# Project stage: q, v and routing columns leave PSUM through VectorE with a separate bias add; bias matmul narrowed

A Trainium2 kernel in raw Bass, reviewed for correctness before it was run.

## The reference

~~~python
import numpy as np
import jax
import jax.numpy as jnp
def _softmax(x, axis=-1):
    return jax.nn.softmax(x, axis=axis)
def _gelu(x):
    return jax.nn.gelu(x, approximate=True)
def _silu(x):
    return jax.nn.silu(x)
def _sigmoid(x):
    return jax.nn.sigmoid(x)
def _layernorm(x, axis=-1, eps=1e-05):
    m = jnp.mean(x, axis=axis, keepdims=True)
    v = jnp.var(x, axis=axis, keepdims=True)
    return (x - m) / jnp.sqrt(v + eps)
def _scatter_add(tgt, idx, src, axis=0):
    return tgt.at[idx].add(src)
def _segment_sum(src, seg, n):
    return jax.ops.segment_sum(src, seg, n)
kernel_name = 'mk_prb_d1_jaxref_r8_7efaf9'
def setup_inputs(seed: int=0):
    np.random.seed(seed)
    _w = jnp.asarray
    def _L0_attn_setup():
        import jax, jax.numpy as jnp
        import numpy as np
        import math
        N_HEADS = 16
        FACTOR = 5
        key = jax.random.key(seed)
        ks = jax.random.split(key, 9)
        B, T, D = (2, 256, 128)
        s = D ** (-0.5)
        return {'x': jax.random.normal(ks[0], (B, T, D), dtype=jnp.float32), 'Wq': jax.random.normal(ks[1], (D, D), dtype=jnp.float32) * s, 'bq': jnp.zeros((D,), dtype=jnp.float32), 'Wk': jax.random.normal(ks[2], (D, D), dtype=jnp.float32) * s, 'bk': jnp.zeros((D,), dtype=jnp.float32), 'Wv': jax.random.normal(ks[3], (D, D), dtype=jnp.float32) * s, 'bv': jnp.zeros((D,), dtype=jnp.float32), 'Wo': jax.random.normal(ks[4], (D, D), dtype=jnp.float32) * s, 'bo': jnp.zeros((D,), dtype=jnp.float32)}
    _L0_attn_in = _L0_attn_setup()
    def _L0_ffn_setup():
        import jax, jax.numpy as jnp
        import numpy as np
        import math
        MAX_NORM = 0.95
        CURVATURE = 1.0
        TOP_K = 2
        EPS = 1e-07
        def _project_to_ball(x):
            norm = jnp.clip(jnp.linalg.norm(x, axis=-1, keepdims=True), EPS, None)
            scale = jnp.where(norm > MAX_NORM, MAX_NORM / norm, jnp.ones_like(norm))
            return x * scale
        key = jax.random.key(seed)
        ks = jax.random.split(key, 8)
        B, N, D, E, F = (2, 256, 128, 8, 512)
        x = jax.random.normal(ks[0], (B, N, D), dtype=jnp.float32)
        c = jax.random.normal(ks[1], (E, D), dtype=jnp.float32)
        centroids = c / jnp.linalg.norm(c, axis=-1, keepdims=True) * 0.5
        Wp = jax.random.normal(ks[2], (D, D), dtype=jnp.float32) * 0.02
        bp = jnp.zeros((D,), dtype=jnp.float32)
        W1 = jax.random.normal(ks[3], (E, D, F), dtype=jnp.float32) * 0.02
        b1 = jnp.zeros((E, F), dtype=jnp.float32)
        W2 = jax.random.normal(ks[4], (E, F, D), dtype=jnp.float32) * 0.02
        b2 = jnp.zeros((E, D), dtype=jnp.float32)
        return {'x': x, 'centroids': centroids, 'Wp': Wp, 'bp': bp, 'W1': W1, 'b1': b1, 'W2': W2, 'b2': b2}
    _L0_ffn_in = _L0_ffn_setup()
    _d = {'L0_attn_x': _L0_attn_in['x'], 'L0_attn_Wq': _L0_attn_in['Wq'], 'L0_attn_bq': _L0_attn_in['bq'], 'L0_attn_Wk': _L0_attn_in['Wk'], 'L0_attn_bk': _L0_attn_in['bk'], 'L0_attn_Wv': _L0_attn_in['Wv'], 'L0_attn_bv': _L0_attn_in['bv'], 'L0_attn_Wo': _L0_attn_in['Wo'], 'L0_attn_bo': _L0_attn_in['bo'], 'L0_ffn_centroids': _L0_ffn_in['centroids'], 'L0_ffn_Wp': _L0_ffn_in['Wp'], 'L0_ffn_bp': _L0_ffn_in['bp'], 'L0_ffn_W1': _L0_ffn_in['W1'], 'L0_ffn_b1': _L0_ffn_in['b1'], 'L0_ffn_W2': _L0_ffn_in['W2'], 'L0_ffn_b2': _L0_ffn_in['b2']}
    _x0 = _d['L0_attn_x']
    _d['L0_attn_x'] = jax.random.normal(jax.random.fold_in(jax.random.key(seed), 1), (32, 256, 128), dtype=_x0.dtype)
    del _x0
    return _d
def reference(L0_attn_x, L0_attn_Wq, L0_attn_bq, L0_attn_Wk, L0_attn_bk, L0_attn_Wv, L0_attn_bv, L0_attn_Wo, L0_attn_bo, L0_ffn_centroids, L0_ffn_Wp, L0_ffn_bp, L0_ffn_W1, L0_ffn_b1, L0_ffn_W2, L0_ffn_b2):
    def _L0_attn_ref(x, Wq, bq, Wk, bk, Wv, bv, Wo, bo):
        import jax, jax.numpy as jnp
        import numpy as np
        import math
        N_HEADS = 16
        FACTOR = 5
        B, T, D = x.shape
        H = N_HEADS
        Hd = D // H
        scale = Hd ** (-0.5)
        def proj(W, b):
            return (x @ W + b).reshape(B, T, H, Hd).transpose(0, 2, 1, 3)
        q = proj(Wq, bq)
        k = proj(Wk, bk)
        v = proj(Wv, bv)
        q_norm = jnp.sum(jnp.abs(q), axis=-1)
        u = min(int(FACTOR * math.log(T)), T)
        _, index = jax.lax.top_k(q_norm, u)
        scores = jnp.einsum('bhqd,bhkd->bhqk', q, k) * scale
        causal = jnp.tril(jnp.ones((T, T), dtype=bool))
        scores = jnp.where(causal, scores, -jnp.inf)
        sel_scores = jnp.take_along_axis(scores, index[..., None], axis=2)
        sel_attn = jax.nn.softmax(sel_scores, axis=-1)
        sel_out = jnp.einsum('bhut,bhtd->bhud', sel_attn, v)
        attn_output = jnp.zeros_like(q)
        bI = jnp.arange(B)[:, None, None]
        hI = jnp.arange(H)[None, :, None]
        attn_output = attn_output.at[bI, hI, index].set(sel_out)
        out = attn_output.transpose(0, 2, 1, 3).reshape(B, T, D)
        return out @ Wo + bo
    def _L0_ffn_ref(x, centroids, Wp, bp, W1, b1, W2, b2):
        import jax, jax.numpy as jnp
        import numpy as np
        import math
        MAX_NORM = 0.95
        CURVATURE = 1.0
        TOP_K = 2
        EPS = 1e-07
        def _project_to_ball(x):
            norm = jnp.clip(jnp.linalg.norm(x, axis=-1, keepdims=True), EPS, None)
            scale = jnp.where(norm > MAX_NORM, MAX_NORM / norm, jnp.ones_like(norm))
            return x * scale
        B, N, D = x.shape
        E = centroids.shape[0]
        x_hyper = _project_to_ball(x @ Wp + bp)
        c_proj = _project_to_ball(centroids)
        x_norm_sq = jnp.sum(x_hyper * x_hyper, axis=-1)
        c_norm_sq = jnp.sum(c_proj * c_proj, axis=-1)
        x_norm_sq = jnp.clip(x_norm_sq, None, 0.99)
        c_norm_sq = jnp.clip(c_norm_sq, None, 0.99)
        dot = jnp.einsum('bnd,ed->bne', x_hyper, c_proj)
        diff_sq = jnp.maximum(x_norm_sq[..., None] + c_norm_sq - 2.0 * dot, 0.0)
        denom = (1.0 - x_norm_sq)[..., None] * (1.0 - c_norm_sq) + EPS
        arg = jnp.clip(1.0 + 2.0 * diff_sq / denom, 1.0 + EPS, None)
        dist = jnp.arccosh(arg)
        routing_logits = -dist / math.sqrt(CURVATURE)
        top_v, top_i = jax.lax.top_k(routing_logits, TOP_K)
        top_w = jax.nn.softmax(top_v, axis=-1)
        comb = jnp.sum(jax.nn.one_hot(top_i, E, dtype=x.dtype) * top_w[..., None], axis=2)
        h = jax.nn.gelu(jnp.einsum('bnd,edf->bnef', x, W1) + b1, approximate=False)
        y = jnp.einsum('bnef,efd->bned', h, W2) + b2
        out = jnp.einsum('bne,bned->bnd', comb, y)
        return out
    x = L0_attn_x
    xn = _layernorm(x, axis=-1)
    x = x + _L0_attn_ref(xn, L0_attn_Wq, L0_attn_bq, L0_attn_Wk, L0_attn_bk, L0_attn_Wv, L0_attn_bv, L0_attn_Wo, L0_attn_bo) + _L0_ffn_ref(xn, L0_ffn_centroids, L0_ffn_Wp, L0_ffn_bp, L0_ffn_W1, L0_ffn_b1, L0_ffn_W2, L0_ffn_b2)
    return x
_drawn_inputs = setup_inputs
def setup_inputs(seed=0):
    import zlib
    import numpy as np
    out = dict(_drawn_inputs(seed))
    spreads = {'L0_attn_bq': (0.0, 0.1),
     'L0_attn_bk': (0.0, 0.8),
     'L0_attn_bv': (0.0, 0.1),
     'L0_attn_bo': (0.0, 0.1),
     'L0_ffn_bp': (0.0, 0.1),
     'L0_ffn_b1': (0.0, 0.451),
     'L0_ffn_b2': (0.0, 0.1)}
    factors = {}
    for name, (base, spread) in spreads.items():
        noise = np.random.default_rng([zlib.crc32(name.encode()), seed]).standard_normal(out[name].shape)
        drawn = base * np.exp(spread * noise) if base else spread * noise
        out[name] = jnp.asarray(drawn.astype(out[name].dtype))
    for name, factor in factors.items():
        out[name] = (out[name] * factor).astype(out[name].dtype)
    return out
~~~

## The kernel before

This version passed the check below.

Parts that the change does not touch are left out, as marked.

~~~python
import concourse.bass as bass
from concourse import mybir
from contextlib import ExitStack
import math
F32 = mybir.dt.float32
F32R = mybir.dt.float32r
BF16 = mybir.dt.bfloat16
I32 = mybir.dt.int32
U32 = mybir.dt.uint32
ALU = mybir.AluOpType
ACT = mybir.ActivationFunctionType
AX = mybir.AxisListType
P = 128
B, T, D = 32, 256, 128
H, HD = 16, 8
TOP_Q = min(int(5 * math.log(T)), T)
E, F = 8, 512
LN_EPS, EPS, MAX_NORM, MAX_SQ = 1e-5, 1e-7, 0.95, 0.99
TC = T // P
NT = B * TC
NTOK = B * T
HG = 4
NG = H // HG
SL = HG * TOP_Q
NS = H * TOP_Q
GB = P // H
QB = B // GB
FC = F // P
SPANS = ((0, 9), (9, 19), (19, B))
SN = SPANS[-1][0] * TC
TILE = 256
FULL = NTOK // TILE
LT = FULL + E - 1
LIST = LT * TILE
BW = D + 2
AW = BW + D
NOWHERE = 1 << 20
B_INITS = tuple((5 * n, min(5 * n + 5, LT)) for n in range(8))
A_INITS = tuple((3 * n, 3 * n + 3) for n in range(4))
A_LATE = tuple((12 + 5 * n, min(17 + 5 * n, LT)) for n in range(6))
SCALE = HD ** -0.5
BC = 8
WM = 4 * F + BC
WSLOTS = 3
SLOT_TILES = LT // WSLOTS
assert LT % WSLOTS == 0
BIG = 1e30
TINY = 1e-30
G0 = 2 * D
X0 = G0 + E
NP = X0 + D
KEEP = X0
BO0 = NP
NBR = NP + D
NB1 = E * (FC + 1)
assert B == E * FC
class Chain:
    def __init__(self, eng, sem):
        self.eng, self.sem, self.n = eng, sem, 0
    def __call__(self, ins):
        self.n += 1
        ins.then_inc(self.sem, 1)
        self.eng.wait_ge(self.sem, self.n)
class Nth:
    def __init__(self, it, off, size, count):
# ... lines 66 to 70 left out
    @property
    def exists(self):
        return not self.known or 0 <= self.n < self.count
    def mod(self, m):
# ... lines 75 to 82 left out
class Space:
    def __init__(self, nc, stack, stage):
        self.nc, self.stack, self.stage = nc, stack, stage
    def sb(self, name, shape, dt=F32):
        return self.stack.enter_context(self.nc.sbuf_tensor(f"{self.stage}_{name}", shape, dt))
    def ps(self, name, shape, dt=F32):
        return self.stack.enter_context(self.nc.psum_tensor(f"{self.stage}_{name}", shape, dt))
    def sem(self, name):
        return self.stack.enter_context(self.nc.semaphore(f"{self.stage}_{name}"))
def ds(start, size):
    return bass.ds(start, size)
def prepare(nc, k, early, a):
    with ExitStack() as stack:
# ... lines 96 to 116 left out
        cn_ready, cscale_ready, cproj_ready = s.sem("cn_ready"), s.sem("cscale_ready"), s.sem("cproj_ready")
        tposed, t_copied, products, parts_ready, parts_moved = (s.sem(n) for n in (
            "tposed", "t_copied", "products", "parts_ready", "parts_moved"))
        block = stack.enter_context(nc.Block())
        loads = [
            (cent[:, :], a["centroids"]), (k.w_proj[:, X0:NP], a["Wp"]), (k.w_proj[:, 0:D], a["Wq"]),
            (k.w_proj[:, D:2 * D], a["Wv"]), (k.wk[:, :], a["Wk"]), (k.wo[:, :], a["Wo"]),
            (bias_rows[NB1:NB1 + 1, :], a["bk"].rearrange("(o d) -> o d", o=1)),
            (bias_rows[NB1 + 1:NB1 + 2, :], a["bp"].rearrange("(o d) -> o d", o=1)),
            (row[:, 0:D], a["bq"].rearrange("(o d) -> o d", o=1)),
            (row[:, D:2 * D], a["bv"].rearrange("(o d) -> o d", o=1)),
            (row[:, X0:NP], a["bp"].rearrange("(o d) -> o d", o=1)),
            (row[:, BO0:NBR], a["bo"].rearrange("(o d) -> o d", o=1)),
        ]
# ... lines 131 to 133 left out
        def _(sp):
# ... lines 135 to 140 left out
            for j in range(3):
                sp.dma_start(k.bias3[j:j + 1, :], parts[:, j, :]).then_inc(parts_moved, 16)
            sp.wait_ge(parts_moved, 48)
        @block.gpsimd
        def _(g):
# ... lines 146 to 154 left out
            g.memset(k.later[:, :], -BIG)
            g.memset(k.ones_bf[:, :], 1.0)
            g.iota(ramp_i[:, :], pattern=[[1, T]], base=0, channel_multiplier=0)
            g.iota(k.expert_id[:, :], pattern=[[1, E]], base=0, channel_multiplier=0,
                   allow_small_or_imprecise_dtypes=True)
            g.iota(k.tile_start[:, :], pattern=[[TILE, LT]], base=0, channel_multiplier=0,
                   allow_small_or_imprecise_dtypes=True)
            g.iota(k.meta[:, :, 1, 0], pattern=[[P, NT]], base=0, channel_multiplier=1,
                   allow_small_or_imprecise_dtypes=True)
            g.iota(k.token_in_batch[:, :], pattern=[[P, TC]], base=0, channel_multiplier=1,
                   allow_small_or_imprecise_dtypes=True)
            for unused in (k.unused_a, k.unused_b):
                g.memset(unused[:, :, 0:D], 0.0)
# ... lines 168 to 186 left out
        def _(v):
# ... lines 188 to 202 left out
            v.wait_ge(products, 1)
            v.tensor_copy(k.w_proj[:, G0:X0], ps_m[:, 0, :])
            v.tensor_scalar(k.cent_sq[:, :], ps_m[:, 1, :], MAX_SQ, None, ALU.min)
            chain(v.tensor_copy(row[:, G0:X0], ps_m[0:1, 2, :]))
            chain(v.tensor_copy(parts[:, 0, :], row[:, :]))
            chain(v.tensor_tensor(rest[:, :], row[:, :], parts[:, 0, :], ALU.subtract))
# ... lines 209 to 215 left out
        def _(pe):
            pe.wait_ge(consts, 1)
            pe.wait_ge(loaded, 16 * len(loads))
            pe.wait_ge(cproj_ready, 1)
            pe.transpose(ps_wt[:, :], k.w_proj[:, X0:NP], k.ident[:, :])
            pe.transpose(ps_b[:, :], bias_rows[:, :], k.ident[0:NB1 + 2, 0:NB1 + 2])
            pe.transpose(ps_ct[:, :], cent_sq[:, :], k.ident[0:E, 0:E]).then_inc(tposed, 1)
            pe.wait_ge(t_copied, 1)
            pe.matmul(ps_m[:, 0, :], wp_t[:, :], c_t[:, :], start=True, stop=True)
            pe.matmul(ps_m[:, 1, :], ones_f[:, :], c_tsq[:, :], start=True, stop=True)
            pe.matmul(ps_m[0:1, 2, :], k.b_cols[:, 1:2], c_t[:, :], start=True, stop=True).then_inc(products, 1)
class Early:
    def __init__(self, nc, s, a):
        self.x_in = s.sb("x_in", [P, 2, 2, TC, D])
        self.x_loaded = [s.sem(f"x_loaded{i}") for i in range(2)]
        self.x_d = a["x"].rearrange("(w b) (c p) d -> p w (b c) d", p=P, b=2)
    def load(self, eng, pair):
        i = pair.mod(2)
        eng.dma_start(self.x_in[:, i, :, :, :].rearrange("p b c d -> p (b c) d"),
                      self.x_d[:, ds(pair.n, 1), :, :].rearrange("p w c d -> p (w c) d")).then_inc(self.x_loaded[i], 16)
class Ahead:
    RX, RB, READY = 4, 6, 2
    def __init__(self, nc, k, s, a):
        self.idx_row = s.sb("idx_row", [P, 2, NS])
        self.x_in = s.sb("x_again", [P, self.RX, TC, D])
        self.row_b = s.sb("row_b", [P, self.RB, TC, BW])
        self.idx_loaded = [s.sem(f"idx_loaded{i}") for i in range(2)]
        self.x_loaded = [s.sem(f"x_loaded{i}") for i in range(self.RX)]
        self.b_loaded = [s.sem(f"b_loaded{i}") for i in range(self.RB)]
        self.x_d = a["x"].rearrange("b (c p) d -> p b c d", p=P)
        self.xn_d = k.xn_dram[:, :].rearrange("(b c p) d -> p b c d", p=P, c=TC)
        self.idx_d = k.idx_dram[:, :].rearrange("(b h) r -> b (h r)", h=H)
    def load_idx(self, eng, b):
        eng.dma_start(self.idx_row[:, b % 2, :], self.idx_d[b:b + 1, :].to_broadcast([P, NS])
                      ).then_inc(self.idx_loaded[b % 2], 16)
    def load_x(self, eng, b):
        eng.dma_start(self.x_in[:, b % self.RX, :, :], self.x_d[:, b:b + 1, :, :].rearrange("p b c d -> p (b c) d")
                      ).then_inc(self.x_loaded[b % self.RX], 16)
    def load_b(self, eng, b):
        eng.dma_start(self.row_b[:, b % self.RB, :, 0:D], self.xn_d[:, b:b + 1, :, :].rearrange("p b c d -> p (b c) d")
                      ).then_inc(self.b_loaded[b % self.RB], 16)
def project(nc, k, early, ahead, a):
    XR = 4
    RANKS, CHOICES, LAG = 11, 14, 5
    GN = max(e - b for b, e in SPANS) * TC
    with ExitStack() as stack:
        s = Space(nc, stack, "project")
        xn = s.sb("xn", [P, XR, TC, D])
        xn_t = s.sb("xn_t", [P, 2, T])
        stats = s.sb("stats", [P, 2, TC, 6])
        mv = s.sb("mv", [P, XR, TC, 2])
        squares = s.sb("squares", [P, B + LAG, 2, TC])
        roots = s.sb("roots", [P, B + LAG, 2, TC])
        shift = s.sb("shift", [P, XR, TC])
        minus_mean = s.sb("minus_mean", [P, XR, TC])
        sq = s.sb("sq", [P, 2, TC, D])
        w_raw = s.sb("w_raw", [P, 2, 2, 2 * P])
        w_split = s.sb("w_split", [P, 2, 2, 2, 2 * P], F32R)
        q_norm = s.sb("q_norm", [P, TC, B, H])
        norm_sq = s.sb("norm_sq", [P, NT])
        qn_t = s.sb("qn_t", [P, 2, T])
        top8 = s.sb("top8", [P, 8])
        idx_u = s.sb("idx_u", [P, QB, 32], U32)
        idx_f = s.sb("idx_f", [P, QB, TOP_Q])
        idx_rows = s.sb("idx_rows", [P, SL])
        xs = s.sb("xs", [P, GN])
        xs2 = s.sb("xs2", [P, GN])
        xsq = s.sb("xsq", [P, GN])
# ... lines 284 to 293 left out
        hot = s.sb("hot", [P, 2, NT, E], BF16)
        spot = s.sb("spot", [P, 2, E, NT])
        run = s.sb("run", [P, 2, E, NT])
        own_spot = run
        steps_up = s.sb("steps_up", [P, 2, E, NT])
        zeros = s.sb("zeros", [P, E])
        total = s.sb("total", [P, 2, E])
        tiles_i = s.sb("tiles_i", [P, 2, E], I32)
        tiles_f = s.sb("tiles_f", [P, 2, E])
        ends = s.sb("ends", [P, 2, E])
        ps_xt = s.ps("ps_xt", [P, 2, T])
        ps_pr = [s.ps(f"ps_pr{i}", [P, TC, 512]) for i in range(2)]
        ps_k = [s.ps(f"ps_k{i}", [P, T]) for i in range(2)]
        ps_late = s.ps("ps_late", [P, 512])
        ps_qn, ps_idx = ps_late[:, 0:T], ps_late[:, T:T + P]
        ps_rank, ps_cnt = [ps_pr[j][:, 0, :] for j in range(2)], [ps_pr[j][:, 1, :] for j in range(2)]
        xn_stored, w_loaded, w_stored = ([s.sem(f"{n}{i}") for i in range(2)] for n in ("xn_stored", "w_loaded", "w_stored"))
        (bias_stored, w_hi_made, w_made, stats_made, aggregated, var_ready, rstd_ready, xn_made, x_tposed, xt_copied,
         projected, kept) = (s.sem(n) for n in (
            "bias_stored", "w_hi_made", "w_made", "stats_made", "aggregated", "var_ready", "rstd_ready", "xn_made",
            "x_tposed", "xt_copied", "projected", "kept"))
        (shift_made, squared, summed, qn_tposed, qn_copied, topped, idx_stored, idx_loaded, idx_tposed, measured, chosen, ranked,
         place_links, rad_links, rad_made, root_made) = (s.sem(n) for n in (
            "shift_made", "squared", "summed", "qn_tposed", "qn_copied", "topped", "idx_stored", "idx_loaded", "idx_tposed", "measured", "chosen",
            "ranked", "place_links", "rad_links", "rad_made", "root_made"))
        block = stack.enter_context(nc.Block())
        x_in, x_loaded = early.x_in, early.x_loaded
        xn_d = k.xn_dram[:, :].rearrange("(w c p) d -> p w c d", p=P, c=2 * TC)
        w1_d = a["W1"].rearrange("e d (u c f) -> d e u c f", u=2, c=2)
        w2_d = a["W2"].rearrange("e (u c f) d -> f e u c d", u=2, c=2)
        ws_d = k.w_dram[:, 0:4 * F].rearrange("(e p) (q u f) -> p e q u f", p=P, q=4, u=2)
        idx_of = k.idx_dram[:, :].rearrange("(g p) r -> p g r", p=P)
        idx_quads = k.idx_dram[:, :].rearrange("(n j) r -> n (j r)", j=HG)
        assert B // 2 == E * 2 and FC == 4
        first, last_batch = Nth(0, 0, B, B), Nth(0, B - 1, B, B)
        def pair_of(b):
            return Nth(0, b.off // 2, B // 2, B // 2)
        def batches(step):
            for off in range(B):
# ... lines 333 to 340 left out
        def init_tiles(eng, list_d, tile, t0, t1, inited):
            eng.dma_start(list_d[t0 * TILE:t1 * TILE, :].rearrange("(t p h) c -> p t (h c)", p=P, h=2),
                          tile.unsqueeze(1).to_broadcast([P, t1 - t0, tile.shape[1]])).then_inc(inited, 16)
        def over_experts(ap):
            return ap.unsqueeze(2).to_broadcast([P, ap.shape[1], E])
        def over_tokens(ap, n):
            return ap.unsqueeze(1).to_broadcast([P, n, E])
        @block.sync
        def _(sp):
# ... lines 350 to 369 left out
            def step(w):
                i = w.mod(2)
                sp.wait_ge(xn_made, w.upto(each=2))
                sp.dma_start(xn_d[:, ds(w.n, 1), :, :].rearrange("p w c d -> p (w c) d"),
                             xn[:, 2 * i:2 * i + 2, :, :].rearrange("p b c d -> p (b c) d")).then_inc(xn_stored[i], 16)
                if w.plus(2).exists:
                    early.load(sp, w.plus(2))
                if w.after(1):
                    store_w(w.plus(-1))
                if w.plus(1).exists:
                    load_w(w.plus(1))
                for n, (t0, t1) in enumerate(B_INITS):
# ... lines 382 to 393 left out
            for off in range(B // 2):
                step(Nth(0, off, B // 2, B // 2))
            store_w(pair_of(last_batch))
            store_idx(2)
            load_idx(2)
# ... lines 399 to 414 left out
        def _(g_):
# ... lines 416 to 431 left out
            def measure(g, part):
# ... lines 433 to 447 left out
                if part == 3:
                    link(g_.tensor_tensor(prod[:, 0:n, :], k.qvg[:, own(g), G0:X0], over_experts(xs2[:, 0:n]), ALU.mult))
                    link(g_.tensor_tensor(diff[:, i, 0:n, :], diff[:, i, 0:n, :], prod[:, 0:n, :], ALU.add))
                if part == 4:
# ... lines 452 to 485 left out
        def _(v):
            def moments(b, between, after):
                i, x = b.mod(2), b.mod(XR)
                if b.after(XR):
                    v.wait_ge(xn_made, b.upto(lag=XR))
                v.wait_ge(x_loaded[x // 2], pair_of(b).upto(each=16, ring=2))
                for c in range(TC):
                    last = v.bn_stats(stats[:, i, c, :], x_in[:, x // 2, x % 2, c, :])
                last.then_inc(stats_made, 1)
                between()
                v.wait_ge(stats_made, b.upto())
                for c in range(TC):
                    last = v.bn_aggr(mv[:, x, c, :], stats[:, i, c, :])
                last.then_inc(aggregated, 1)
                after()
                v.wait_ge(aggregated, b.upto())
                v.tensor_scalar(minus_mean[:, x, :], mv[:, x, :, 0], -1.0, None, ALU.mult)
                v.tensor_scalar(squares[:, b.n, 0, :], mv[:, x, :, 1], LN_EPS, None, ALU.add).then_inc(var_ready, 1)
            def sums(b):
                v.wait_ge(kept, b.upto())
                v.tensor_scalar(squares[:, b.n + LAG, 1, :], norm_sq[:, b.n * TC:(b.n + 1) * TC], EPS * EPS, None, ALU.max
                                ).then_inc(squared, 1)
                v.tensor_reduce(q_norm[:, :, ds(b.n, 1), :].rearrange("p c b h -> p (c b) h"),
                                k.q_of(b).rearrange("p c (h d) -> p c h d", d=HD), AX.X, ALU.add, apply_absolute_value=True
                                ).then_inc(summed, 1)
            def rank(g, n):
                i, r = g % 2, n // 3 * 8
                if n == 0:
                    v.wait_ge(qn_copied, g + 1)
                if g + n:
                    v.wait_ge(topped, g * (RANKS + 1) + n)
                if n % 3 == 0:
                    v.max(top8[:, :], qn_t[:, i, :]).then_inc(topped, 1)
                elif n % 3 == 1:
                    v.max_index(idx_u[:, g, r:r + 8], top8[:, :], qn_t[:, i, :]).then_inc(topped, 1)
                else:
                    v.match_replace(qn_t[:, i, :], top8[:, :], qn_t[:, i, :], -1.0).then_inc(topped, 1)
                if n == RANKS - 1:
                    v.wait_ge(topped, g * (RANKS + 1) + RANKS)
# ... lines 525 to 539 left out
                    last = v.tensor_scalar(d, d, 1.0, 1.0 + EPS, ALU.add, ALU.max)
                elif m == 0:
                    last = v.tensor_reduce(k.arg[:, j, sl], d, AX.X, ALU.min)
                elif m == 1:
                    last = v.tensor_tensor(c, d, over_experts(k.arg[:, j, sl]), ALU.is_equal)
                elif m == 2:
                    last = v.scalar_tensor_tensor(c, c, -float(E), over_tokens(k.expert_id[:, :], w), ALU.mult, ALU.add)
                elif m == 3:
                    last = v.tensor_reduce(best[:, 0:w], c, AX.X, ALU.min)
                elif m == 4:
                    last = v.tensor_tensor(hot[:, j, sl, :], c, over_experts(best[:, 0:w]), ALU.is_equal)
                else:
                    last = v.scalar_tensor_tensor(d, hot[:, 0, sl, :], BIG, d, ALU.mult, ALU.add)
                last.then_inc(chosen, 1)
            def nothing():
                pass
            for j in range(3):
                moments(first.plus(j), nothing, nothing)
            def step(b):
                g, at = phase(b, 11)
                ranks = {1: (0, 1), 2: (2, 3), 3: (4, 5), 4: (6, 7), 5: (8, 9, 10)}.get(at + 1, ()) if g >= 0 else ()
                h, choices = 0, ()
                for span, (_, b1) in enumerate(SPANS):
                    when, each = b.n - b1 - 8, 2 if span == 0 else 3
                    if 0 <= when and when * each < CHOICES:
                        h, choices = span, tuple(range(when * each, min(CHOICES, (when + 1) * each)))
                def rank_one():
                    for n in ranks[0:1]:
                        rank(g, n)
                def rank_more():
                    for n in ranks[1:]:
                        rank(g, n)
                if b.plus(3).exists:
                    moments(b.plus(3), rank_one, rank_more)
                else:
                    rank_one()
                    rank_more()
                for n in choices[0:1]:
                    choose(h, n)
                if b.plus(-2).exists:
                    sums(b.plus(-2))
                for n in choices[1:]:
                    choose(h, n)
            batches(step)
            sums(last_batch.plus(-1))
            sums(last_batch)
            v.memset(zeros[:, :], 0.0)
            v.memset(steps_up[:, :, :, :], 0.0)
            rad_chain = Chain(v, rad_links)
            def radicand(n0, n1):
                own_n = slice(n0, n1)
                v.tensor_scalar(k.rad[:, :, own_n], k.arg[:, :, own_n], -1.0, None, ALU.add)
                rad_chain(v.tensor_scalar(a_plus[:, :, own_n], k.arg[:, :, own_n], 1.0, None, ALU.add))
                v.tensor_tensor(k.rad[:, :, own_n], k.rad[:, :, own_n], a_plus[:, :, own_n], ALU.mult).then_inc(rad_made, 1)
            last_span = len(SPANS) - 1
            v.wait_ge(chosen, last_span * CHOICES)
            radicand(0, SN)
            for n in range(RANKS):
                rank(QB - 1, n)
            for n in range(CHOICES):
                choose(last_span, n)
            v.wait_ge(chosen, (last_span + 1) * CHOICES)
            radicand(SN, NT)
# ... lines 603 to 636 left out
        @block.tensor
        def _(pe):
            def turn(b):
                i = b.mod(2)
                pe.wait_ge(xn_made, b.upto())
                if b.after(1):
                    pe.wait_ge(xt_copied, b.upto(lag=1))
                for c in range(TC):
                    last = pe.transpose(ps_xt[:, i, c * P:(c + 1) * P], xn[:, b.mod(XR), c, :], k.ident[:, :])
                last.then_inc(x_tposed, 1)
            def turn_sums(g):
                pe.wait_ge(summed, (g + 1) * GB)
                if g:
                    pe.wait_ge(qn_copied, g)
                for c in range(TC):
                    last = pe.transpose(ps_qn[:, c * P:(c + 1) * P],
                                        q_norm[:, c, g * GB:(g + 1) * GB, :].rearrange("p b h -> p (b h)"), k.ident[:, :])
                last.then_inc(qn_tposed, 1)
            turn(first)
            def step(b):
                i = b.mod(2)
                if b.plus(1).exists:
                    turn(b.plus(1))
                g, at = phase(b, 10)
                if g >= 0 and at == 0:
                    turn_sums(g)
                pe.wait_ge(xt_copied, b.upto())
                if b.after(2):
                    pe.wait_ge(kept, b.upto(lag=2))
                for c in range(TC):
                    pe.matmul(ps_pr[i][:, c, 0:NP], k.ones_bf[0:3, :], k.bias3[:, 0:NP], start=True, stop=False)
                    pe.matmul(ps_pr[i][:, c, 0:NP], xn_t[:, i, c * P:(c + 1) * P], k.w_proj[:, :], start=False, stop=True)
                pe.matmul(ps_k[i][:, :], k.wk[:, :], xn_t[:, i, :], start=True, stop=True).then_inc(projected, 1)
            batches(step)
            turn_sums(QB - 1)
            pe.wait_ge(kept, B)
            for spans, columns in ((len(SPANS) - 1, slice(0, SN)), (len(SPANS), slice(SN, NT))):
                pe.wait_ge(chosen, spans * CHOICES)
                for j in range(2):
                    mask = hot[:, j, columns, :].rearrange("p n e -> p e n")
                    pe.matmul(ps_rank[j].rearrange("p (e n) -> p e n", e=E)[:, :, columns], k.minus_rest[:, :], mask,
                              start=True, stop=True)
                    last = pe.matmul(ps_cnt[j].rearrange("p (e n) -> p e n", e=E)[:, :, columns], k.ones_bf[:, :], mask,
                                     start=True, stop=True)
            last.then_inc(ranked, 1)
            pe.wait_ge(idx_loaded, 16 * QB)
            pe.transpose(ps_idx[0:SL, :], idx_rows[:, :], k.ident[:, :]).then_inc(idx_tposed, 1)
        @block.scalar
        def _(act):
            def copy_xt(b):
                i = b.mod(2)
                act.wait_ge(x_tposed, b.upto())
                if b.after(2):
                    act.wait_ge(projected, b.upto(lag=2))
                act.activation(xn_t[:, i, :], ps_xt[:, i, :], ACT.Copy).then_inc(xt_copied, 1)
            def copy_sums(g):
                act.wait_ge(qn_tposed, g + 1)
                if g >= 2:
                    act.wait_ge(topped, (g - 1) * (RANKS + 1))
                act.activation(qn_t[:, g % 2, :], ps_qn, ACT.Copy).then_inc(qn_copied, 1)
            def norm(b):
                x = b.mod(XR)
                if b.after(XR):
                    act.wait_ge(xn_stored[x // 2], pair_of(b).upto(lag=2, each=16, ring=2))
                    act.wait_ge(x_tposed, b.upto(lag=XR))
                act.wait_ge(shift_made, b.upto())
                for c in range(TC):
# ... lines 704 to 707 left out
            norm(first.plus(1))
            copy_xt(first)
            def step(b):
                i = b.mod(2)
                if b.plus(1).exists:
                    copy_xt(b.plus(1))
                if b.plus(2).exists:
                    norm(b.plus(2))
                g, at = phase(b, 10)
                if g >= 0 and at == 0:
                    copy_sums(g)
                if i == 0:
                    w = pair_of(b)
                    act.wait_ge(w_loaded[w.mod(2)], w.upto(each=32, ring=2))
                    if w.after(2):
                        act.wait_ge(w_stored[w.mod(2)], w.upto(lag=2, each=16, ring=2))
                    act.activation(w_split[:, w.mod(2), :, 0, :], w_raw[:, w.mod(2), :, :], ACT.Copy).then_inc(w_hi_made, 1)
                act.wait_ge(projected, b.upto())
                act.activation(k.qvg[:, ds(b.n * TC, TC), :], ps_pr[i][:, :, 0:KEEP], ACT.Copy)
                act.activation(k.k_t[:, ds(b.n * T, T)], ps_k[i][:, :], ACT.Identity, bias=k.b_cols[:, 0:1])
                for c in range(TC):
                    last = act.activation(sq[:, i, c, :], ps_pr[i][:, c, X0:NP], ACT.Square,
                                          accum_out=norm_sq[:, ds(b.n * TC + c, 1)])
                last.then_inc(kept, 1)
            batches(step)
            copy_sums(QB - 1)
            for t0, t1 in A_LATE:
                init_tiles(act, k.rows_a_dram, a_unused, t0, t1, k.a_inited)
            act.wait_ge(rad_made, 2)
            act.activation(k.root[:, :, SN:NT], k.rad[:, :, SN:NT], ACT.Sqrt)
class Slots:
    def __init__(self, nc, k, s):
        self.k = k
        self.w = s.sb("w", [P, WSLOTS, WM], F32R)
        self.w_d = k.w_dram[:, :].rearrange("(e p) m -> p e m", p=P)
        self.w1_loaded, self.w2_loaded = ([s.sem(f"{n}{i}") for i in range(WSLOTS)] for n in ("w1_loaded", "w2_loaded"))
    def load_up(self, eng, i, e):
        eng.dma_start(self.w[:, i, 0:2 * F].bitcast(F32), self.w_d[:, ds(e, 1), 0:2 * F].rearrange("p e m -> p (e m)")
                      ).then_inc(self.w1_loaded[i], 16)
    def load_down(self, eng, i, e):
        eng.dma_start(self.w[:, i, 2 * F:WM].bitcast(F32), self.w_d[:, ds(e, 1), 2 * F:WM].rearrange("p e m -> p (e m)")
                      ).then_inc(self.w2_loaded[i], 16)
    def load_first(self, eng, i):
# ... lines 751 to 753 left out
def attend(nc, k, slots, ahead):
    RX, RA, RB, LEAD = ahead.RX, 5, ahead.RB, 5
    with ExitStack() as stack:
# ... lines 757 to 783 left out
        ps_at, ps_out = ps_end[:, 0:T], ps_end[:, T:2 * T]
        a_loaded, a_sent = ([s.sem(f"{n}{i}") for i in range(RA)] for n in ("a_loaded", "a_sent"))
        b_sent = [s.sem(f"b_sent{i}") for i in range(RB)]
        (pick_made, q_gathered, q_masked, scored, maxed, exped, p_tposed,
         p_copied, valued, o_masked, o_turned, sel_made, placed, at_copied, out_made, based, back_made,
         inverted, a_meta, b_meta, weights_made, tables_made, tile_links, apart_made, back_too) = (s.sem(n) for n in (
            "pick_made", "q_gathered", "q_masked", "scored", "maxed",
            "exped", "p_tposed", "p_copied", "valued", "o_masked", "o_turned", "sel_made", "placed", "at_copied",
            "out_made", "based", "back_made", "inverted", "a_meta", "b_meta", "weights_made", "tables_made", "tile_links", "apart_made",
            "back_too"))
        block = stack.enter_context(nc.Block())
        first, last_batch = Nth(0, 0, B, B), Nth(0, B - 1, B, B)
        def batches(step):
            for off in range(B):
                step(Nth(0, off, B, B))
        def v_of(b, c, g):
            n = b.n * TC + c
            return k.qvg[:, n:n + 1, D + 32 * g:D + 32 * (g + 1)].rearrange("p o d -> p (o d)")
        def hot_of(b, c, g):
            halves = pick[:, b.mod(2), c, g * SL:(g + 1) * SL].bitcast(BF16)
            return halves.rearrange("p (s w) -> p s w", w=2)[:, :, 1]
        @block.sync
        def _(sp):
# ... lines 807 to 814 left out
            def load_a(b):
                i = b.n % RA
                if b.after(RA):
                    sp.wait_ge(a_sent[i], 32 * (b.n // RA))
                sp.dma_start(row_a[:, i, :, 0:D], ahead.xn_d[:, ds(b.n, 1), :, :].rearrange("p b c d -> p (b c) d")
                             ).then_inc(a_loaded[i], 16)
            def load_b(b):
# ... lines 822 to 825 left out
            def init_partial(e):
                partial_d = k.partial_dram[:, :].rearrange("(t p h) d -> t p (h d)", p=P, h=2)
                t = sp.value_load(k.last_tile[:, 1, e:e + 1], min_val=0, max_val=LT - 1)
                sp.dma_start(partial_d[ds(t, 1), :, :].rearrange("t p c -> (t p) c"), k.zero_rows).then_inc(k.partial_inited, 16)
            for n in range(2):
                load_a(first.plus(n))
                load_idx(first.plus(2 + n))
            def step(b):
                if b.plus(4).exists:
                    load_idx(b.plus(4))
                if b.plus(2).exists:
                    load_x(b.plus(2))
                    load_a(b.plus(2))
                if b.n > 0 and b.plus(LEAD).exists:
                    load_b(b.plus(LEAD))
                if 8 <= b.n < 8 + E:
# ... lines 842 to 847 left out
        def _(g):
# ... lines 849 to 865 left out
            def step(b):
                if b.n == LEAD:
                    g.wait_ge(k.a_inited, 16 * (len(A_INITS) + len(A_LATE)))
                scatter_b(b)
                if b.plus(-LEAD).exists:
                    scatter_a(b.plus(-LEAD))
            batches(step)
# ... lines 873 to 880 left out
        def _(v):
# ... lines 882 to 897 left out
            def maxes(b):
# ... lines 899 to 902 left out
                for half in range(2):
                    v.tensor_reduce(minus_max[:, i, 2 * half:2 * half + 2], ps_s[:, 2 * half:2 * half + 2, :], AX.X, ALU.max,
                                    negate=True).then_inc(maxed, 1)
            def mask_o(b):
                i = b.mod(2)
# ... lines 908 to 919 left out
            def normalise(b):
# ... lines 921 to 925 left out
                v.tensor_tensor(sel[:, i, :].rearrange("p (g w) -> p g w", g=NG), ps_o2.rearrange("p (g w) -> p g w", g=NG),
                                rden[:, i, :].unsqueeze(2).to_broadcast([SL, NG, HG * HD]), ALU.mult).then_inc(sel_made, 1)
            def base(b):
                i = b.n % RA
# ... lines 930 to 1017 left out
        def _(act):
# ... lines 1019 to 1039 left out
            def attention(b):
                act.wait_ge(placed, b.upto())
                if b.after(2):
                    act.wait_ge(out_made, b.upto(lag=2))
                act.activation(at[:, b.mod(2), :], ps_at, ACT.Copy).then_inc(at_copied, 1)
            def turned(b, half):
                i = b.mod(2)
                act.wait_ge(p_tposed, b.upto(each=2, part=half))
                if half == 0 and b.after(2):
                    act.wait_ge(valued, b.upto(lag=2))
                act.activation(p_t[:, i, :, half * 2 * SL:(half + 1) * 2 * SL], ps_p[half], ACT.Copy).then_inc(p_copied, 1)
            exps(first, 0)
            exps(first, 1)
# ... lines 1053 to 1159 left out
def experts(nc, k, slots, out):
    N = 2 * LT
    RING, PR, YT, YR, WR = 10, 4, 6, 8, WSLOTS
    with ExitStack() as stack:
# ... lines 1164 to 1247 left out
        def _(g):
            list_bound, token_bound = g.snap(LIST - 1), g.snap(NTOK - 1)
            for j in range(N):
                r = j % YR
                g.wait_ge(y_copied, j + 1)
                for h_ in range(2):
                    if second(j):
                        g.indirect_dma_start(out=out_d, out_offset=bass.IndirectOffsetOnAxis(ap=dest[:, r, h_:h_ + 1], axis=0),
                                             in_=y_rows[:, r, h_, :], in_offset=None,
                                             bounds_check=token_bound, oob_is_err=False).then_inc(scattered[r], 16)
                    else:
                        g.indirect_dma_start(out=k.partial_dram[:, :],
                                             out_offset=bass.IndirectOffsetOnAxis(ap=dest[:, r, h_:h_ + 1], axis=0),
                                             in_=y_rows[:, r, h_, :], in_offset=None,
                                             bounds_check=list_bound, oob_is_err=False).then_inc(scattered[r], 16)
            for r, count in sent(N):
                g.wait_ge(scattered[r], count)
        @block.tensor
        def _(pe):
            def turn_in(j):
# ... lines 1268 to 1270 left out
                for h_ in range(2):
                    last = pe.transpose(ps_x[:, h_ * P:(h_ + 1) * P], rows_of(j)[:, h_, 0:D], k.ident[:, :])
                last.then_inc(x_tposed, 1)
            def three(out, w_hi, w_lo, m_hi, m_lo, start, stop):
                pe.matmul(out, w_hi, m_hi, start=start, stop=False)
# ... lines 1276 to 1320 left out
        def _(act):
            for j in range(N):
                i, n = j % 2, j % WR
                act.wait_ge(w2_loaded[n], 16 * (j // WR + 1))
                for half in range(2):
# ... lines 1326 to 1333 left out
                    if j >= 2:
                        act.wait_ge(downed, j - 1)
                    act.activation(h_hi[:, i, part, :], h[:, i, part, :], ACT.Copy).then_inc(h_hi_made, 1)
        @block.vector
        def _(v):
            def x_split(j):
                i = j % 2
                v.wait_ge(x_tposed, j + 1)
                if j >= 2:
                    v.wait_ge(upped, 2 * (j - 1))
# ... lines 1344 to 1386 left out
class Kept:
    def __init__(self, nc, s):
# ... lines 1389 to 1424 left out
        self.xn_dram = nc.dram_tensor("xn_scratch", (NTOK, D), F32).ap()
        self.partial_dram = nc.dram_tensor("partial_scratch", (LIST, D), F32).ap()
        self.rows_a_dram = nc.dram_tensor("rows_a_scratch", (LIST, AW), F32).ap()
        self.rows_b_dram = nc.dram_tensor("rows_b_scratch", (LIST, BW), F32).ap()
        self.w_dram = nc.dram_tensor("w_scratch", (E * P, WM), F32).ap()
        self.idx_dram = nc.dram_tensor("idx_scratch", (B * H, TOP_Q), F32).ap()
# ... lines 1431 to 1444 left out
_INS = ["L0_attn_x", "L0_attn_Wq", "L0_attn_bq", "L0_attn_Wk", "L0_attn_bk", "L0_attn_Wv", "L0_attn_bv", "L0_attn_Wo",
        "L0_attn_bo", "L0_ffn_centroids", "L0_ffn_Wp", "L0_ffn_bp", "L0_ffn_W1", "L0_ffn_b1", "L0_ffn_W2", "L0_ffn_b2"]
def kernel(**inputs):
# ... lines 1448 to 1452 left out
    for name in _INS:
        x = _np.ascontiguousarray(inputs[name])
        arrays[f"in_{name}"] = x
        args[name.split("_")[-1]] = nc.dram_tensor(f"in_{name}", x.shape, mybir.dt.from_np(x.dtype), kind="ExternalInput").ap()
    out = nc.dram_tensor("out_0", (B, T, D), F32, kind="ExternalOutput").ap()
# ... lines 1458 to 1461 left out
~~~

## The change

The change takes work off TensorE and ScalarE in the projection loop. The bias of the q, v and routing columns is spread over all partitions once, by a K=3 matmul into `ps_late`, and kept in SBUF as `bias_all`. Each batch then needs a bias matmul only for the `X0:NP` columns. VectorE adds `bias_all` while it moves columns `0:KEEP` from PSUM into `k.qvg`, and ScalarE keeps the K copy and the squared norm. A new semaphore `evicted` tells TensorE and the later reductions when that move is done.

~~~diff
--- before.py
+++ after.py
@@ -261,8 +261,9 @@
     with ExitStack() as stack:
         s = Space(nc, stack, "project")
         xn = s.sb("xn", [P, XR, TC, D])
         xn_t = s.sb("xn_t", [P, 2, T])
+        bias_all = s.sb("bias_all", [P, KEEP])
         stats = s.sb("stats", [P, 2, TC, 6])
         mv = s.sb("mv", [P, XR, TC, 2])
         squares = s.sb("squares", [P, B + LAG, 2, TC])
         roots = s.sb("roots", [P, B + LAG, 2, TC])
@@ -308,11 +309,11 @@
         ps_qn, ps_idx = ps_late[:, 0:T], ps_late[:, T:T + P]
         ps_rank, ps_cnt = [ps_pr[j][:, 0, :] for j in range(2)], [ps_pr[j][:, 1, :] for j in range(2)]
         xn_stored, w_loaded, w_stored = ([s.sem(f"{n}{i}") for i in range(2)] for n in ("xn_stored", "w_loaded", "w_stored"))
         (bias_stored, w_hi_made, w_made, stats_made, aggregated, var_ready, rstd_ready, xn_made, x_tposed, xt_copied,
-         projected, kept) = (s.sem(n) for n in (
+         projected, kept, evicted, bias_spread, bias_kept) = (s.sem(n) for n in (
             "bias_stored", "w_hi_made", "w_made", "stats_made", "aggregated", "var_ready", "rstd_ready", "xn_made",
-            "x_tposed", "xt_copied", "projected", "kept"))
+            "x_tposed", "xt_copied", "projected", "kept", "evicted", "bias_spread", "bias_kept"))
         (shift_made, squared, summed, qn_tposed, qn_copied, topped, idx_stored, idx_loaded, idx_tposed, measured, chosen, ranked,
          place_links, rad_links, rad_made, root_made) = (s.sem(n) for n in (
             "shift_made", "squared", "summed", "qn_tposed", "qn_copied", "topped", "idx_stored", "idx_loaded", "idx_tposed", "measured", "chosen",
             "ranked", "place_links", "rad_links", "rad_made", "root_made"))
@@ -500,10 +501,16 @@
                 after()
                 v.wait_ge(aggregated, b.upto())
                 v.tensor_scalar(minus_mean[:, x, :], mv[:, x, :, 0], -1.0, None, ALU.mult)
                 v.tensor_scalar(squares[:, b.n, 0, :], mv[:, x, :, 1], LN_EPS, None, ALU.add).then_inc(var_ready, 1)
+            def evict(b):
+                i = b.mod(2)
+                v.wait_ge(projected, b.upto())
+                v.tensor_tensor(k.qvg[:, b.n * TC:(b.n + 1) * TC, :], ps_pr[i][:, :, 0:KEEP],
+                                bias_all[:, :].unsqueeze(1).to_broadcast([P, TC, KEEP]), ALU.add).then_inc(evicted, 1)
             def sums(b):
                 v.wait_ge(kept, b.upto())
+                v.wait_ge(evicted, b.upto())
                 v.tensor_scalar(squares[:, b.n + LAG, 1, :], norm_sq[:, b.n * TC:(b.n + 1) * TC], EPS * EPS, None, ALU.max
                                 ).then_inc(squared, 1)
                 v.tensor_reduce(q_norm[:, :, ds(b.n, 1), :].rearrange("p c b h -> p (c b) h"),
                                 k.q_of(b).rearrange("p c (h d) -> p c h d", d=HD), AX.X, ALU.add, apply_absolute_value=True
@@ -554,8 +561,11 @@
             def nothing():
                 pass
             for j in range(3):
                 moments(first.plus(j), nothing, nothing)
+            v.wait_ge(bias_spread, 1)
+            v.tensor_copy(bias_all[:, :], ps_late[:, 0:KEEP]).then_inc(bias_kept, 1)
+            v.wait_ge(bias_kept, 1)
             def step(b):
                 g, at = phase(b, 11)
                 ranks = {1: (0, 1), 2: (2, 3), 3: (4, 5), 4: (6, 7), 5: (8, 9, 10)}.get(at + 1, ()) if g >= 0 else ()
                 h, choices = 0, ()
@@ -573,15 +583,18 @@
                     moments(b.plus(3), rank_one, rank_more)
                 else:
                     rank_one()
                     rank_more()
+                if b.plus(-1).exists:
+                    evict(b.plus(-1))
                 for n in choices[0:1]:
                     choose(h, n)
                 if b.plus(-2).exists:
                     sums(b.plus(-2))
                 for n in choices[1:]:
                     choose(h, n)
             batches(step)
+            evict(last_batch)
             sums(last_batch.plus(-1))
             sums(last_batch)
             v.memset(zeros[:, :], 0.0)
             v.memset(steps_up[:, :, :, :], 0.0)
@@ -651,8 +664,9 @@
                 for c in range(TC):
                     last = pe.transpose(ps_qn[:, c * P:(c + 1) * P],
                                         q_norm[:, c, g * GB:(g + 1) * GB, :].rearrange("p b h -> p (b h)"), k.ident[:, :])
                 last.then_inc(qn_tposed, 1)
+            pe.matmul(ps_late[:, 0:KEEP], k.ones_bf[0:3, :], k.bias3[:, 0:KEEP], start=True, stop=True).then_inc(bias_spread, 1)
             turn(first)
             def step(b):
                 i = b.mod(2)
                 if b.plus(1).exists:
@@ -662,15 +676,17 @@
                     turn_sums(g)
                 pe.wait_ge(xt_copied, b.upto())
                 if b.after(2):
                     pe.wait_ge(kept, b.upto(lag=2))
+                    pe.wait_ge(evicted, b.upto(lag=2))
                 for c in range(TC):
-                    pe.matmul(ps_pr[i][:, c, 0:NP], k.ones_bf[0:3, :], k.bias3[:, 0:NP], start=True, stop=False)
-                    pe.matmul(ps_pr[i][:, c, 0:NP], xn_t[:, i, c * P:(c + 1) * P], k.w_proj[:, :], start=False, stop=True)
+                    pe.matmul(ps_pr[i][:, c, 0:NP], xn_t[:, i, c * P:(c + 1) * P], k.w_proj[:, :], start=True, stop=False)
+                    pe.matmul(ps_pr[i][:, c, X0:NP], k.ones_bf[0:3, :], k.bias3[:, X0:NP], start=False, stop=True)
                 pe.matmul(ps_k[i][:, :], k.wk[:, :], xn_t[:, i, :], start=True, stop=True).then_inc(projected, 1)
             batches(step)
             turn_sums(QB - 1)
             pe.wait_ge(kept, B)
+            pe.wait_ge(evicted, B)
             for spans, columns in ((len(SPANS) - 1, slice(0, SN)), (len(SPANS), slice(SN, NT))):
                 pe.wait_ge(chosen, spans * CHOICES)
                 for j in range(2):
                     mask = hot[:, j, columns, :].rearrange("p n e -> p e n")
@@ -722,9 +738,8 @@
                     if w.after(2):
                         act.wait_ge(w_stored[w.mod(2)], w.upto(lag=2, each=16, ring=2))
                     act.activation(w_split[:, w.mod(2), :, 0, :], w_raw[:, w.mod(2), :, :], ACT.Copy).then_inc(w_hi_made, 1)
                 act.wait_ge(projected, b.upto())
-                act.activation(k.qvg[:, ds(b.n * TC, TC), :], ps_pr[i][:, :, 0:KEEP], ACT.Copy)
                 act.activation(k.k_t[:, ds(b.n * T, T)], ps_k[i][:, :], ACT.Identity, bias=k.b_cols[:, 0:1])
                 for c in range(TC):
                     last = act.activation(sq[:, i, c, :], ps_pr[i][:, c, X0:NP], ACT.Square,
                                           accum_out=norm_sq[:, ds(b.n * TC + c, 1)])
~~~

## The check

The check is the build for the chip, then a run in the instruction-level simulator with its race detector on. The run must end, and the outputs must be finite and agree with the reference within bounds. The ways it can end:

A. it passes
B. a data race: two accesses to the same memory (SBUF, PSUM or DRAM) that nothing orders, a PSUM bank conflict among them
C. a semaphore race: a wait that different increments can meet, or an increment or clear that is not ordered with a wait and can change what the wait sees
D. deadlock or hang: instructions wait on each other for ever, whether the build finds the cycle, the simulator stops, or the run times out
E. NaN or inf turns up in an output or on the way
F. wrong values: finite, but they differ from the reference by more than the check allows
G. a read of memory that was never written or still holds another tile's data, or an access out of bounds
H. the build refuses the kernel: no space, an operand or instruction that the hardware rules do not allow, or a check of the builder such as low-precision accumulation
I. the chip stops the program with an error

## The review, before the run

**Bias setup.** TensorE writes `ps_late[:, 0:KEEP]` first in its stream. VectorE waits for `bias_spread`, copies, then waits for `bias_kept`. The next writer of `ps_late` is `turn_sums(0)`, which waits for `summed` >= 8. Those increments follow the copy on VectorE, so this is ordered. 264 fp32 columns fit one bank.

**`evicted` counts.** `evict(b.plus(-1))` runs in steps 1 to 31 and `evict(last_batch)` after the loop, giving 32 increments. `sums(b)` waits for `b.upto()`, TensorE for lag 2, and the tail for `B`. All can be met.

**PSUM reuse.** TensorE waits for both `kept` and `evicted` of batch b-2 before it writes `ps_pr[i]`. The ranking matmuls that reuse `ps_pr` wait for `B` on both. Safe.

**`k.qvg` readers.** `sums` waits for `evicted` before it increments `squared`. GpSimd's `measure` needs `xs2`, which must come from norms behind `squared`. Its `qvg` read should therefore be ordered after the eviction, although part of that code is not shown.

**Deadlock.** VectorE step b waits for projection b-1. TensorE step b-1 needs the eviction of b-3, done in VectorE step b-2. At TensorE step 10, `turn_sums(0)` needs `sums(7)`, issued in VectorE step 9, which needs only projection 8. The evict also precedes `choose` within a step. No cycle found.

**Accumulation.** The full-width matmul has `start=True` over `0:NP`. The bias matmul then accumulates on `X0:NP`, where the bits are set. Columns `0:KEEP` never see a `stop=True` of their own. By the Trainium skill's PSUM page `last_mm` has no effect on the chip, so the values are right; a strict group check in the simulator is a small risk.

**Operands and numerics.** The add has one PSUM input and one SBUF input, both starting at partition 0, with shapes [128, 2, 264]. `bias_all` costs 1056 bytes per partition. The bias still comes from the same three bf16 parts, so only rounding changes.

**Least trusted: `evict` against the Squares on ScalarE.** `ps_pr[i]` is [P, 2, 512] fp32, so each `c` is exactly one 2 KiB bank. Columns 0:264 and 264:392 of one `c` lie in the same bank and the same partitions.

VectorE waits only for `projected` and then reads `ps_pr[i][:, :, 0:KEEP]`. ScalarE waits only for the same `projected` and then reads `ps_pr[i][:, c, X0:NP]` for the Square. Neither engine waits for the other on that batch. `sums` waits for `kept` only after the evict, and ScalarE never waits for `evicted`.

The two can also meet in time. By the skill's cycle figures the evict is about (120+528)/0.96 = 675 ns. ScalarE spends about (172+256)/1.2 = 357 ns on the K copy, then runs two Squares on these banks. If VectorE starts when `projected` arrives, they overlap. Over 32 batches this is hard to avoid.

The bytes are disjoint and both are reads, so an address-based view sees nothing. The Trainium skill's PSUM page says the unit is bank × quadrant, and that a ScalarE read against a VectorE read collides too. Before the change ScalarE alone read `ps_pr` in this loop, in program order.

The existing code respects banks elsewhere. `turn` waits for `xt_copied` with lag 1 although `ps_xt` has two halves, because both share one bank. `maxes` in `attend` seems to split `ps_s` in halves of one bank each, though the shape of `ps_s` is not shown.

What stays open is whether the detector counts two reads as a bank conflict. If it looks only at pairs with a write, this version should pass.

Chances: A 0.41, B 0.49, C 0.01, D 0.02, E 0.01, F 0.02, G 0.01, H 0.02, I 0.01.

Forecast: B

## The result

The version failed with a data race.

~~~text
PsumBankConflict: PSUM bank conflict (core 0): Activation READ(project_ps_pr0) and the earlier DVE READ(project_ps_pr0) both use PSUM bank 1, partitions 0-31, and nothing orders them: the earlier instruction is DVE instruction #53 and engine Activation is only synchronized with DVE instructions through #39. Two engines may not access one 2048-byte PSUM bank within the same 32-partition quadrant at the same time, reads included and whether or not their bytes overlap (here partitions 0-127 on DVE and 0-127 on Activation): the bank is one single-ported RAM per partition and the hardware does not arbitrate. On trn2 the NEFF runs to completion and NRT reports TRAINIUM_NC_ERROR_TYPE_PSUM_COLLISION (NRT_EXEC_COMPLETED_WITH_ERR, code 1004), a colliding read can return corrupted data and a colliding Activation or DVE write is mostly dropped; measured for every pairing of a PE write, an Activation read or write and a DVE read or write in one block, clean across quadrants and across banks. Order the two with a semaphore wait, or put them on different banks. (neuron-cc's scheduler fences such pairs, in a pass concourse does not run; Tile serializes the accesses to each PSUM bank.)
Prior Instruction I-729 : DVE TensorTensor wait:S[project_projected]>=1 out=[dt.float32@kept_qvg_set:[[16896, 128], [1, 528]]] in=[dt.float32@project_ps_pr0_set:[[1024, 128], [512, 2], [1, 264]], dt.float32@project_bias_all_set:[[264, 128], [0, 2], [1, 264]]] op=AluOpType.add  update:S[project_evicted]++1
Current Instruction I-1853 : ACT Activation out=[dt.float32@project_sq_set:[[512, 128], [1, 128]], dt.float32@project_norm_sq_set:[[64, 128], [1, 1]]] in=[dt.float32@project_ps_pr0_set+264:[[1024, 128], [1, 128]], 0, 1, 0] func=ActivationFunctionType.Square 
~~~

## The repair

A later version passed the same check. Against the failing version:

~~~diff
--- before.py
+++ after.py
@@ -298,19 +298,21 @@
         own_spot = run
         steps_up = s.sb("steps_up", [P, 2, E, NT])
         zeros = s.sb("zeros", [P, E])
         total = s.sb("total", [P, 2, E])
         tiles_i = s.sb("tiles_i", [P, 2, E], I32)
         tiles_f = s.sb("tiles_f", [P, 2, E])
         ends = s.sb("ends", [P, 2, E])
         ps_xt = s.ps("ps_xt", [P, 2, T])
         ps_pr = [s.ps(f"ps_pr{i}", [P, TC, 512]) for i in range(2)]
-        ps_k = [s.ps(f"ps_k{i}", [P, T]) for i in range(2)]
+        ps_ky = [s.ps(f"ps_ky{i}", [P, 2, T]) for i in range(2)]
+        ps_k = [ps_ky[i][:, 0, :] for i in range(2)]
+        ps_y = [ps_ky[i][:, 1, :].rearrange("p (c d) -> p c d", c=TC) for i in range(2)]
         ps_late = s.ps("ps_late", [P, 512])
         ps_qn, ps_idx = ps_late[:, 0:T], ps_late[:, T:T + P]
         ps_rank, ps_cnt = [ps_pr[j][:, 0, :] for j in range(2)], [ps_pr[j][:, 1, :] for j in range(2)]
         xn_stored, w_loaded, w_stored = ([s.sem(f"{n}{i}") for i in range(2)] for n in ("xn_stored", "w_loaded", "w_stored"))
         (bias_stored, w_hi_made, w_made, stats_made, aggregated, var_ready, rstd_ready, xn_made, x_tposed, xt_copied,
          projected, kept, evicted, bias_spread, bias_kept) = (s.sem(n) for n in (
             "bias_stored", "w_hi_made", "w_made", "stats_made", "aggregated", "var_ready", "rstd_ready", "xn_made",
             "x_tposed", "xt_copied", "projected", "kept", "evicted", "bias_spread", "bias_kept"))
         (shift_made, squared, summed, qn_tposed, qn_copied, topped, idx_stored, idx_loaded, idx_tposed, measured, chosen, ranked,
@@ -672,22 +674,24 @@
                 if b.plus(1).exists:
                     turn(b.plus(1))
                 g, at = phase(b, 10)
                 if g >= 0 and at == 0:
                     turn_sums(g)
                 pe.wait_ge(xt_copied, b.upto())
                 if b.after(2):
                     pe.wait_ge(kept, b.upto(lag=2))
                     pe.wait_ge(evicted, b.upto(lag=2))
+                pe.matmul(ps_y[i], k.ones_bf[0:3, :], k.bias3[:, X0:NP].unsqueeze(1).to_broadcast([3, TC, D]),
+                          start=True, stop=False)
                 for c in range(TC):
-                    pe.matmul(ps_pr[i][:, c, 0:NP], xn_t[:, i, c * P:(c + 1) * P], k.w_proj[:, :], start=True, stop=False)
-                    pe.matmul(ps_pr[i][:, c, X0:NP], k.ones_bf[0:3, :], k.bias3[:, X0:NP], start=False, stop=True)
-                pe.matmul(ps_k[i][:, :], k.wk[:, :], xn_t[:, i, :], start=True, stop=True).then_inc(projected, 1)
+                    pe.matmul(ps_pr[i][:, c, 0:KEEP], xn_t[:, i, c * P:(c + 1) * P], k.w_proj[:, 0:KEEP], start=True, stop=True)
+                    pe.matmul(ps_y[i][:, c, :], xn_t[:, i, c * P:(c + 1) * P], k.w_proj[:, X0:NP], start=False, stop=(c == TC - 1))
+                pe.matmul(ps_k[i], k.wk[:, :], xn_t[:, i, :], start=True, stop=True).then_inc(projected, 1)
             batches(step)
             turn_sums(QB - 1)
             pe.wait_ge(kept, B)
             pe.wait_ge(evicted, B)
             for spans, columns in ((len(SPANS) - 1, slice(0, SN)), (len(SPANS), slice(SN, NT))):
                 pe.wait_ge(chosen, spans * CHOICES)
                 for j in range(2):
                     mask = hot[:, j, columns, :].rearrange("p n e -> p e n")
                     pe.matmul(ps_rank[j].rearrange("p (e n) -> p e n", e=E)[:, :, columns], k.minus_rest[:, :], mask,
@@ -733,21 +737,21 @@
                 if g >= 0 and at == 0:
                     copy_sums(g)
                 if i == 0:
                     w = pair_of(b)
                     act.wait_ge(w_loaded[w.mod(2)], w.upto(each=32, ring=2))
                     if w.after(2):
                         act.wait_ge(w_stored[w.mod(2)], w.upto(lag=2, each=16, ring=2))
                     act.activation(w_split[:, w.mod(2), :, 0, :], w_raw[:, w.mod(2), :, :], ACT.Copy).then_inc(w_hi_made, 1)
                 act.wait_ge(projected, b.upto())
-                act.activation(k.k_t[:, ds(b.n * T, T)], ps_k[i][:, :], ACT.Identity, bias=k.b_cols[:, 0:1])
+                act.activation(k.k_t[:, ds(b.n * T, T)], ps_k[i], ACT.Identity, bias=k.b_cols[:, 0:1])
                 for c in range(TC):
-                    last = act.activation(sq[:, i, c, :], ps_pr[i][:, c, X0:NP], ACT.Square,
+                    last = act.activation(sq[:, i, c, :], ps_y[i][:, c, :], ACT.Square,
                                           accum_out=norm_sq[:, ds(b.n * TC + c, 1)])
                 last.then_inc(kept, 1)
             batches(step)
             copy_sums(QB - 1)
             for t0, t1 in A_LATE:
                 init_tiles(act, k.rows_a_dram, a_unused, t0, t1, k.a_inited)
             act.wait_ge(rad_made, 2)
             act.activation(k.root[:, :, SN:NT], k.rad[:, :, SN:NT], ACT.Sqrt)
 class Slots:
~~~

## Which parts matter

Each of these was run through the same check:

- only the part of the repair at lines 307 to 307 (from `ps_k = [s.ps(f"ps_k{i}", [P, T]) for i in range(2)]`) of the failing version: failed with a data race, as before
- the repair without its part at lines 681 to 684 (from `for c in range(TC):`) of the failing version: read memory that it had not written, or went out of bounds ("RuntimeError: Attempt to read data for psum tensor project_ps_ky0 (id: 8) accessed memory that's uninitialized")
- the repair without its part at lines 742 to 744 (from `act.activation(k.k_t[:, ds(b.n * T, T)], ps_k[i][:, :], ACT.Identity, `) of the failing version: read memory that it had not written, or went out of bounds ("RuntimeError: Attempt to read data for psum tensor project_ps_pr0 (id: 6) accessed memory that's uninitialized")

## Why

**The fault.** The change gives `ps_pr[i]` a second reader on another engine. VectorE's `evict` reads `ps_pr[i][:, :, 0:KEEP]`. ScalarE's Squares still read `ps_pr[i][:, c, X0:NP]`. Before the change ScalarE did both reads, one after the other in its own stream.

`ps_pr[i]` is `[P, TC, 512]` in fp32, so one `c` is 512 × 4 = 2048 bytes, one PSUM bank. `KEEP` and `X0` are both 264 and `NP` is 392. Columns 0 to 263 and 264 to 391 of one `c` therefore share a bank on all 128 partitions.

Both engines wait for `projected` with `b.upto()`, and neither waits for the other on the same batch. `sums` does wait for `kept`, but after the eviction in VectorE's stream. ScalarE never waits for `evicted`.

**The message.** The prior instruction is the VectorE add with `wait:S[project_projected]>=1`, so it is the eviction of batch 0. The current one reads `project_ps_pr0_set+264`. That offset is `c = 0`, since `c = 1` would give 512 + 264 = 776. Its outputs start at offset 0 of `sq` and `norm_sq`, so it is the first Square of batch 0. ScalarE is synchronized with VectorE through #39 and the eviction is #53. The same pair of reads recurs by the code for both `c` in every batch; the run stopped at the first one.

**The repair.** Three parts work together.
- The allocation makes `ps_ky[i]` a full bank, with `ps_k` in one half and `ps_y` in the other.
- The matmuls put the `X0:NP` projection and its bias into `ps_y` and write only `0:KEEP` into `ps_pr`.
- The Squares read `ps_y`.

Of the `ps_pr` and `ps_ky` banks, VectorE in the batch loop now reads only those of `ps_pr` and ScalarE only those of `ps_ky`. `projected` orders both behind TensorE, and the waits on `kept` and `evicted` order TensorE behind both. The unordered pair is gone, so this is a cure.

The part runs bear this out. With the allocation alone the data race remains, because the Squares still read `ps_pr`. Without the matmul part, ScalarE reads a `ps_y` that nobody wrote (`project_ps_ky0`). Without the ScalarE part, the Squares read columns of `ps_pr0` that are no longer written.

Sharing a bank between `ps_y` and `ps_k` needs care with `start=True`, which clears the written-bits of the whole bank. The repair finishes the `ps_y` group before it issues the `ps_k` matmul. The single broadcast bias matmul replaces two narrower ones. No run shows whether that form was needed; two separate starts were not run. Within the ScalarE part, `ps_k[i][:, :]` becoming `ps_k[i]` is only a change of spelling.

A smaller fix would be `v.wait_ge(kept, b.upto())` at the head of `evict`. It orders the two engines but serialises them. Not run.

**Not settled.** The message says that nothing orders the two reads. It does not say that they overlapped in simulated time. The failing version's `0:KEEP` columns had no `stop=True` of their own; the repair gives them one, and no run separates whether that mattered.

## On a chip

Yes, it can do harm: if the two reads overlap, the chip raises a PSUM collision, the run ends with code 1004, and a colliding read can return wrong data in `k.qvg` or `norm_sq`. This rests on the tool message and on the skill page on PSUM that the review cites, which reports a ScalarE read against a VectorE read colliding even at disjoint columns. That the two overlap in time on a chip rests only on the review's estimate.

## The review in hindsight

The review named the right pair, the right bank and the right letter. The deciding step was the bank arithmetic, "each `c` is exactly one 2 KiB bank", together with the observation that both engines wait only for `projected`.

It left 0.41 on a pass because "What stays open is whether the detector counts two reads as a bank conflict". The rule it had just cited already included reads, and the message confirms that the checker follows it.

The estimate of overlap in time was not needed, since the message turns on missing order.

One supporting remark was not backed by the printed code: that `maxes` splits `ps_s` "in halves of one bank each". The shape of `ps_s` is in lines left out; it is `[SL, NG, 512]` in fp32, so each half takes two banks. The `ps_xt` example does hold: `[P, 2, T]` in fp32 is 2 KiB, and `turn` waits with lag 1.

## What to carry to other kernels

When part of a PSUM evacuation moves to another engine, list for each bank every engine that touches it between two TensorE writes. Two readers released by the same semaphore are not ordered with each other by it, and disjoint columns of one 2 KiB bank do not make them safe, reads included. Check that each such pair uses different banks or different 32-partition quadrants, or has a wait on the earlier reader's completion between them, and that the next TensorE write to a bank and quadrant waits for every reader of it. If two results are repacked into one bank on the same 32-partition quadrants, finish one accumulation group before the next `start=True` there, and check that no engine reads the first result while TensorE writes the second.
